# A change to a kernel

A Trainium2 kernel in raw Bass. Each change is traced through the code before it is run; then its result is given, and at the end why.

## The inputs

From the reference program:

~~~python
kernel_name = 'mk_metaformer_d1_conv_nhwc256_r2_9c6d52'
~~~

The reference program's inputs, by name, type and shape:

~~~text
x: float32 [1, 256, 64, 128]
L0_conv_protein_pair: float32 [1, 256, 256, 64]
L0_conv_compound_pair: float32 [1, 64, 64, 64]
L0_conv_z_mask: float32 [1, 256, 64, 1]
L0_conv_ln_w: float32 [128]
L0_conv_ln_b: float32 [128]
L0_conv_lnc_w: float32 [64]
L0_conv_lnc_b: float32 [64]
L0_conv_gate_w: float32 [128, 64]
L0_conv_gate_b: float32 [64]
L0_conv_lin_w: float32 [128, 64]
L0_conv_lin_b: float32 [64]
L0_conv_eg_w: float32 [128, 128]
L0_conv_eg_b: float32 [128]
L0_conv_as_w: float32 [64, 128]
L0_conv_as_b: float32 [128]
L0_ffn_Wr: float32 [128, 8]
L0_ffn_br: float32 [8]
L0_ffn_ln_g: float32 [8, 128]
L0_ffn_ln_b: float32 [8, 128]
L0_ffn_W1: float32 [8, 128, 512]
L0_ffn_b1: float32 [8, 512]
L0_ffn_W2: float32 [8, 512, 128]
L0_ffn_b2: float32 [8, 128]
~~~

## The kernel

This version passes the check below. Parts that the changes do not touch are left out, as marked.

~~~python
import numpy as np
import concourse.bass as bass
from concourse import mybir
from contextlib import ExitStack
f32 = mybir.dt.float32
bf16 = mybir.dt.bfloat16
ALU = mybir.AluOpType
ACT = mybir.ActivationFunctionType
AX = mybir.AxisListType
P = 128
NP, NC, E, C = 256, 64, 128, 64
IC = NP // P
TG = 4
GROUPS = IC * NC // TG
GH = GROUPS // IC
# ... lines 16 to 18 left out
NE, D, H = 8, 128, 512
HC = H // P
NL = NE - 1
NG = 2 * NL
N = NP * NC
RB = 2
TR = RB * P
CAP = N + TR
# ... lines 27 to 29 left out
ROWS = NL * CAP + TR
SCALE = 16.0
ROW = D + 8
# ... lines 33 to 43 stand in the diff
u32 = mybir.dt.uint32
def pipeline(eng, count, unroll, stages, depth=2, before=None, after=None):
    longest = max(max(lag) if isinstance(lag, tuple) else lag for lag, _ in stages)
    peel = -(-(longest + depth) // unroll)
    def step(n, u, top):
        for lag, stage in stages:
            if isinstance(lag, tuple):
                at_work = [not isinstance(n, int) or 0 <= n - l < top for l in lag]
                if any(at_work):
                    stage(n, u, at_work)
                continue
            if isinstance(n, int) and not 0 <= n - lag < top:
                continue
            stage(n - lag, (u - lag) % unroll)
    for n in range(peel * unroll):
        if before and n % unroll == 0:
            before(n)
        step(n, n % unroll, count)
    if after:
        assert after[0] >= count - 1
    with eng.Fori(peel, count // unroll) as t:
        if before:
            before(t * unroll)
        for u in range(unroll):
            step(t * unroll + u, u, count)
    if after and after[0] == count - 1:
        after[1]()
    for n in range(count, count + longest):
        if before and n % unroll == 0:
            before(n)
        step(n, n % unroll, count)
        if after and after[0] == n:
            after[1]()
def wait_reuse(eng, sem, n, depth, base=0):
    if isinstance(n, int) and n < depth:
        if base:
            eng.wait_ge(sem, base)
        return
    eng.wait_ge(sem, n + (base - depth + 1))
def two_lists(eng, stages, before=None):
# ... lines 84 to 103 left out
def build(nc, x, pp, cp, z_mask, ln_w, ln_b, lnc_w, lnc_b, gate_w, gate_b, lin_w, lin_b, eg_w, eg_b,
          as_w, as_b, Wr, br, ffn_g, ffn_b, W1, b1, W2, b2, out, g_dram, row_dram, row2_dram):
    with ExitStack() as ctx:
        def sb(name, shape, dt=f32):
            return ctx.enter_context(nc.sbuf_tensor(name, shape, dt))
# ... lines 109 to 112 left out
        AB = ABz[:, NC:NC + IC * C * NC].rearrange("p (h c j) -> p h c j", h=IC, c=C)
        ABT = sb("ABT", [P, C // 2, P])
        CPz = sb("CPz", [P, C, NC])
        B = sb("B", [P, NC, C])
        CPraw = B
# ... lines 118 to 140 stand in the diff
        xnm, xvv, xrs, xsh = (work[:, a:a + 64].rearrange("p (s t) -> p s t", s=4) for a in (5296, 5360, 5424, 5488))
        Mk = sb("Mk", [P, IC * NC])
        Wz = sb("Wz", [P, 2 * C + E])
        colv = sb("colv", [P, 8])
        asz = sb("asz", [P, 2, E])
        asr = AB[:, 0, 0:2, :].rearrange("p c j -> p (c j)")
        Wr_ident = sb("Wr_ident", [P, NE + P])
        Wrs = Wr_ident[:, 0:NE]
        ident = Wr_ident[:, NE:]
# ... lines 150 to 159 left out
        xk = ABTf[:, 0:2048].rearrange("p (s t e) -> p s t e", s=4, t=TG)
        L = work[:, 3072:3584].rearrange("p (j e) -> p j e", e=NE)
        M1, M2, S1, S2, DL, LT, PA, PB, PT, PID = range(10)
        idx = sb("idx", [P, NC], u32)
        tot = sb("tot", [P, NG], bf16)
        run = sb("run", [P, NG])
        IG = sb("IG", [P, NG])
# ... lines 167 to 171 left out
        tau = sb("tau", [P, 1])
        taui = work[:, 5608:5609].bitcast(i32)
        nti = work[:, 0:2 * NG].bitcast(i32).rearrange("p (v g) -> p v g", v=2)
# ... lines 175 to 186 stand in the diff
                self.oh = take(oh, NE * nj).rearrange("p (j e) -> p j e", e=NE)
                self.rank = take(rank, NG * nj).rearrange("p (g j) -> p g j", g=NG)
                self.ohp = take(ohp, NG * nj // 2).bitcast(bf16).rearrange("p (g j) -> p g j", g=NG)
# ... lines 190 to 195 stand in the diff
        W1s = flat[:, 8192:12288].rearrange("p (e h) -> p e h", e=NE)
        W2s = flat[:, 12288:16384].rearrange("p (e k d) -> p e k d", e=NE, k=HC)
        b1r = CPz[0:1, :, :].rearrange("p c j -> p (c j)")
        ABf = AB[:, :, :, :].rearrange("p h c j -> p (h c j)")
        b2s = ABf[0:1, 0:NE * D]
        b2p = ABf[0:1, 1024:2560].bitcast(bf16).rearrange("p (r n) -> p r n", r=3)
# ... lines 202 to 213 stand in the diff
        gbT = ABf[:, 3200:3216]
        Am = ABf[:, 3328:4352].rearrange("p (e m) -> p e m", e=NE)
        Hf = ABf[:, 0:2 * RB * H].rearrange("p (e q h) -> p e q h", e=2, q=2)
# ... lines 217 to 221 left out
        mean16 = ABf[0:1, 4352:4480]
        ps = [ctx.enter_context(nc.psum_tensor(f"ps{i}", [P, 512], f32)) for i in range(8)]
        S = {n: sem(n) for n in (
# ... lines 225 to 233 stand in the diff
        s = type("S", (), S)
        x_loaded = [sem(f"x_loaded{u}") for u in range(XS)]
        g_stored = [sem(f"g_stored{u}") for u in range(4)]
        g_loaded = [sem(f"g_loaded{u}") for u in range(4)]
        pp_loaded = [sem(f"pp_loaded{u}") for u in range(IC)]
        moved = [sem(f"moved{u}") for u in range(4)]
        scattered = sem("scattered")
        fw_loaded = sem("fw_loaded")
# ... lines 242 to 251 left out
        def _(sp):
# ... lines 253 to 257 left out
            def load_x(n, u):
# ... lines 259 to 265 left out
                if u % 4 == 0:
                    for q in range(2):
                        sp.dma_start(CPraw[q * C:(q + 1) * C, bass.ds(n * 2, 8), :],
                                     cpv[:, bass.ds(n * 2, 8), :]).then_inc(s.cp_loaded, 16)
            for n in range(GROUPS):
                load_x(n, n % XS)
            for h in range(IC):
                if h == 0:
                    for v in range(4):
                        sp.wait_ge(g_stored[v], 16 * (GROUPS // 4))
                else:
# ... lines 277 to 298 stand in the diff
                sp.dma_start(rows_of[NL * CAP:ROWS, :].rearrange("(p b) r -> p b r", b=RB), pad[:, :, 0:width]).then_inc(s.pads_out, 16)
            sp.wait_ge(s.cnt_done, 1)
            for v, (rows_of, width) in enumerate(lists):
                _, counts = nc.values_load_multi_w_load_instructions(nti[0:1, 1, v * NL:(v + 1) * NL], [mybir.EngineType.SP],
                                                                     min_val=0, max_val=N)
                for g in range(NL):
                    sp.dma_start(rows_of[bass.ds(counts[g] + g * CAP, TR), :].rearrange("(p b) r -> p b r", b=RB),
                                 pad[:, :, 0:width]).then_inc(s.pads_out, 16)
            sp.wait_ge(s.f_step, FSTEPS)
            for r in range(3):
                sp.dma_start(b2K[r:r + 1, :], b2p[:, r, :]).then_inc(s.b3f_dma, 16)
# ... lines 310 to 314 left out
            def load_tile(n, u, c, p):
# ... lines 316 to 321 left out
                rows_of, width = lists[p]
# ... lines 323 to 325 left out
        def _(pool):
# ... lines 327 to 337 left out
            pool.affine_select(out=ident[:, :], in_=ident[:, :], compare_op=ALU.not_equal, fill=1.0,
                               base=0, pattern=[[-1, P]], channel_multiplier=1).then_inc(s.p_setup, 1)
# ... lines 340 to 342 left out
            pool.affine_select(out=tri[:, :], in_=tri[:, :], compare_op=ALU.is_ge, fill=0.0,
                               base=-1, pattern=[[1, P]], channel_multiplier=-1).then_inc(s.p_setup, 1)
# ... lines 345 to 360 left out
            rs_x(0, 0)
            for n in range(GROUPS):
                if n % XB == 1 and n // XB + 1 < GROUPS // XB:
# ... lines 364 to 375 stand in the diff
                    if n >= 4:
                        pool.wait_ge(moved[n % 4], 16 * TG * (n // 4))
                    for j in range(TG * n, TG * (n + 1)):
                        pool.indirect_dma_start(row_dram, bass.IndirectOffsetOnAxis(ap=idx[:, j:j + 1], axis=0),
                                                rows[:, j, :], None).then_inc(moved[n % 4], 16)
                def set_keep(b):
                    pool.memset(choices[b].keep, 1.0).then_inc(s.keep_set, 1)
                    pool.wait_ge(s.keep_set, 2 * b + 1)
                    pool.memset(choices[b].keep[:, :, 0:1], 0.0).then_inc(s.keep_set, 1)
                def scatter(j0, j1):
                    for j in range(j0, j1):
# ... lines 387 to 394 stand in the diff
                        move_rows(g)
                    pool.wait_ge(s.blk_done, 2 * PAIRS)
                    set_keep(1)
                    set_keep(2)
# ... lines 399 to 413 stand in the diff
            last_row = pool.to_reg(ROWS - 1)
            def store_tile(n, u, c, p):
                pool.wait_ge(s.y_done, n + 1)
                pool.sem_inc(s.store_next, 1)
                for b in range(RB):
# ... lines 419 to 421 left out
                    else:
                        pool.indirect_dma_start(out_rows, bass.IndirectOffsetOnAxis(ap=Rw[:, u, b, TOK:TOK + 1].bitcast(u32), axis=0),
                                                Rw[:, u, b, 0:D], None, bounds_check=last_token, oob_is_err=False).then_inc(o_stored[u], 16)
# ... lines 425 to 428 left out
        def _(act):
            col = lambda a: a.rearrange("(p o) -> p o", o=1)
# ... lines 431 to 450 left out
            def norm_x(n, u):
# ... lines 452 to 455 left out
                for t in (2, 3):
                    c = u % XB * TG + t
                    i = act.activation(zh[:, u % 2, t, :], xr[:, u, t, :], ACT.Identity, bias=xsh[:, v, c:c + 1],
                                       scale=xrs[:, v, c:c + 1])
# ... lines 460 to 485 left out
            for h in range(IC):
                for m in range(C // 2 // 4):
                    act.wait_ge(s.abT_psum, h * 8 + m + 1)
# ... lines 489 to 495 stand in the diff
                                   ps[2 + m % 4][:, :].rearrange("p (c j) -> p c j", c=8), ACT.Copy).then_inc(s.blk_copied, 1)
                for q in range(PAIRS):
                    if q >= 4 or h:
                        act.wait_ge(s.blk_done, PAIRS * h + q - 3 if q >= 4 else PAIRS * h)
                    act.activation(ppc[:, q % 4, :, :, :], PPb[:, :, :].rearrange("p i (k c) -> p c k i", c=C)[:, 2 * q:2 * q + 2, :, :],
# ... lines 501 to 543 stand in the diff
                        a = act.activation(W2h[:, e, 0, :, :], W2s[:, e, :, :], ACT.Copy, scale=SCALE)
                    a.then_inc(s.w2_high, 1)
                    act.activation(mean16, meanw[0:1, :], ACT.Copy, scale=SCALE)
                    act.wait_ge(s.ft_setup, 1)
                    act.activation(gbT, ps[7][:, 0:2 * NE], ACT.Copy).then_inc(s.gb_kept, 1)
                    act.wait_ge(s.gb_kept, 1)
# ... lines 550 to 556 stand in the diff
            def xT_high(n, u, c, p):
                act.wait_ge(s.xT_psum, n + 1)
                act.activation(xTp[:, u % 5, 0, :], ps[u % 2][:, 0:TR], ACT.Copy).then_inc(s.xT_hi, 1)
# ... lines 560 to 572 left out
        def _(dve):
# ... lines 574 to 576 left out
            def stat_x(b):
                st, m = xstats, xmv
# ... lines 579 to 658 left out
            for q in range(2):
                lo, hi = q * C, (q + 1) * C
                dve.tensor_copy(CPz[lo:hi, q::2, :], CPraw[lo:hi, :, q::2].rearrange("k j c -> k c j")).then_inc(s.cp_done, 1)
            def choose(b):
                h, j0, j1 = BATCHES[b]
                nj, c = j1 - j0, choices[b]
                tails = [TAIL * b]
                def tail(i):
                    i.then_inc(s.tail, 1)
                    tails[0] += 1
                    dve.wait_ge(s.tail, tails[0])
# ... lines 670 to 680 stand in the diff
                    tail(dve.tensor_tensor(c.eqs, L[:, j0:j1, :], bc(c.m12[:, M1 + r, :]), ALU.is_equal))
                    tail(dve.tensor_tensor(c.eqs, c.eqs, k8, ALU.mult))
# ... lines 683 to 695 left out
                for v, group in ((0, PT), (1, PID)):
                    i = dve.tensor_tensor(c.ohp[:, v * NL:(v + 1) * NL, :], c.m12[:, group, :].rearrange("p (o j) -> p o j", o=1).broadcast_to(lj),
                                          over(IG[:, v * NL:(v + 1) * NL], lj), ALU.is_equal)
                tail(i)
                dve.wait_ge(s.keep_set, 2 * b + 2)
                fl = lambda a: a.rearrange("p g j -> p (g j)")
# ... lines 702 to 711 stand in the diff
                dve.tensor_copy(rows[:, j0:j1, TOK:TOK + 1].rearrange("p j o -> p (j o)").bitcast(i32), tokid[:, h, j0:j1])
                dve.tensor_tensor(run[:, :], run[:, :], ps[7][:, 64:64 + NG], ALU.add)
                tail(dve.tensor_tensor(c.base, c.base, ps[7][:, 0:NG], ALU.add))
                if b == len(BATCHES) - 1:
                    dve.tensor_copy(nti[:, 1, :], run[:, :]).then_inc(s.cnt_done, 1)
# ... lines 717 to 720 left out
                if h:
                    for u in range(4):
                        dve.wait_ge(moved[u], 16 * NC // 4)
# ... lines 724 to 726 left out
                dve.wait_ge(s.w_given, b + 1)
                dve.tensor_scalar(rows[:, j0:j1, WLO:WHI + 1], rows[:, j0:j1, WLO:WHI + 1], 1.0 / SCALE, None, ALU.mult).then_inc(s.tail_done, 1)
# ... lines 729 to 801 stand in the diff
                i.then_inc(s.table, 1)
                steps[0] += 1
                dve.wait_ge(s.table, steps[0])
# ... lines 805 to 878 left out
        def _(pe):
# ... lines 880 to 898 left out
            def proj(n, u):
                pe.wait_ge(s.zT_copied, n + 1)
                wait_reuse(pe, s.ab_done, n, 2)
                for t in range(TG):
                    o = ps[2 + 2 * (u % 2) + t // 2][:, (t % 2) * 256:(t % 2) * 256 + 256]
                    i = pe.matmul(o, zT[:, u % 2, t, :], Wz[:, :], start=True, stop=True)
                i.then_inc(s.proj_done, 1)
# ... lines 906 to 912 stand in the diff
                for m in range(C // 2 // 4):
                    if h:
# ... lines 915 to 917 left out
                    if m < 2 and h:
                        pe.wait_ge(s.bT_copied, GH * h)
                    for a in range(4):
# ... lines 921 to 928 stand in the diff
                def beside_zeros(k, c, d):
                    at = NC + (k * C + c) * NC
# ... lines 931 to 933 left out
                for m in range(8):
                    if m >= 4:
                        pe.wait_ge(s.blk_copied, 8 * h + m - 3)
                    elif h:
                        pe.wait_ge(s.as_mul, GH * h)
                        pe.wait_ge(s.x1T_copied, GH * h)
                    for a in range(0, 8, 2):
# ... lines 941 to 943 left out
                        pe.wait_ge(s.pp_copied, PAIRS * h + c // 2 + 1)
                        for d in range(2):
# ... lines 946 to 997 stand in the diff
            def xT(n, u, c, p):
                if p:
# ... lines 1000 to 1062 left out
~~~

## The check

Each version is built for the chip and then run in the instruction-level simulator with its race detector on. The run must end, and the outputs must be finite and agree with the reference within bounds. A version can fail by a data race, a semaphore race, a deadlock, NaN or inf, wrong values, a read of memory that it has not written, or a refusal by the build. The simulator fills memory that was never written with NaN and refuses most reads of bytes that still belong to an earlier tile. The race detector takes semaphore waits and drains, with what follows from them, as order. Queue order serves between TensorE's matmuls and transposes, except in the row-tile case below; on another engine it does not order a compute instruction's write after an earlier compute instruction's read, whatever the distance. It also counts as data races, when nothing orders them, two engines on one PSUM bank and 32-partition quadrant, reads included; two matmuls from different row tiles of one tiling mode into one bank and quadrant; and two Pool instructions in which different Q7 cores both read or both write the same 16 partitions, the cores being counted from each operand's start partition. A wait on an engine's compute instruction covers its earlier compute instructions. Most reads of SBUF or PSUM bytes last written under another tensor's name are refused, padding included.

## Change 1, to the kernel above

~~~diff
--- before.py
+++ after.py
@@ -33,11 +33,11 @@
 R1, RS, SH, WLO, WHI, TOK, POS = range(D, D + 7)
 XN = ROW
 ROW2 = ROW + D
-X1LAG = 4
-STEPS = GH + X1LAG
-SPLIT = 28
+HEAD = 4
+SPLIT = 32
 BATCHES = ((0, 0, NC), (1, 0, SPLIT), (1, SPLIT, NC))
-AHEAD = 7
+AHEAD = 10
+MAGIC = float(0x5F3759DF)
 BIG = 3.0e38
 f16 = mybir.dt.float16
 i32 = mybir.dt.int32
@@ -118,23 +118,17 @@
         rows = sb("rows", [P, NC, ROW])
         xr = rows[:, :, :].rearrange("p j r -> p (j r)")[:, 0:XS * TG * E].rearrange("p (s t e) -> p s t e", s=XS, t=TG)
         work = sb("work", [P, 5632])
+        bh = work[:, 0:512].rearrange("p (s e) -> p s e", s=2)
+        bT = work[:, 1024:1536].rearrange("p (s e) -> p s e", s=2)
+        bst = work[:, 512:896].rearrange("p (j v) -> p j v", v=6)
+        x1st = work[:, 1536:1920].rearrange("p (j v) -> p j v", v=6)
         zh = work[:, 0:1024].rearrange("p (s t e) -> p s t e", s=2, t=TG)
         zT = work[:, 1024:2048].rearrange("p (s t e) -> p s t e", s=2, t=TG)
         ppc = work[:, 0:2048].rearrange("p (s d k i) -> p s d k i", s=4, d=2, k=IC)
         x1T = work[:, 2048:3072].rearrange("p (s t e) -> p s t e", s=2, t=TG)
         sg = work[:, 2048:5120].rearrange("p (s t w) -> p s t w", s=4, t=TG)
         gr = work[:, 3584:5632].rearrange("p (s t e) -> p s t e", s=4, t=TG)
-        stats_ = sb("stats", [P, 96])
-        mv_ = sb("mv", [P, 80])
-        vv_ = sb("vv", [P, 24])
-        rs_ = sb("rs", [P, 24])
-        shift_ = sb("shift", [P, 8])
-        stats2 = stats_[:, :].rearrange("p (s t v) -> p s t v", s=2, t=2 * TG)
-        mv2 = mv_[:, :].rearrange("p (s v t) -> p s v t", s=2, v=5)
-        vv2, rs2 = (a[:, :].rearrange("p (s t) -> p s t", s=2) for a in (vv_, rs_))
-        shift2 = shift_[:, :].rearrange("p (s t) -> p s t", s=2)
-        rsm_ = sb("rsm", [P, 8])
-        rsm2 = rsm_[:, :].rearrange("p (s t) -> p s t", s=2)
+        bsc = sb("bsc", [P, 2, NC])
         half = sb("half", [P, XB * TG])
         xstats = work[:, 5120:5216].rearrange("p (t v) -> p t v", t=XB * TG)
         xmv = work[:, 5216:5296].rearrange("p (v t) -> p v t", v=5)
@@ -175,12 +169,13 @@
         ntf = work[:, 64:64 + 8 * NG].rearrange("p (v g) -> p v g", v=8)
         Q = work[:, 320:328]
         gbM = sb("gbM", [2 * NE, 2 * NE])
-        TAIL, FSTEPS = 25, 16
+        STATS = 16
+        TAIL, FSTEPS = STATS + 23, 16
         EL = 4
         first_row = work[0:1, 512:512 + 2 * TP].bitcast(i32)
         experts = work[0:1, 768:768 + EL + 2 * TP + RING].bitcast(i32)
         class Choice:
-            def __init__(self, space, nj, eqs, oh, rank, ohp, keep, m12, base):
+            def __init__(self, space, nj, eqs, oh, rank, ohp, keep, m12, base, stat):
                 def take(start, size):
                     return space[:, start:start + size]
                 self.eqs = take(eqs, NE * nj).rearrange("p (j e) -> p j e", e=NE)
@@ -190,6 +185,7 @@
                 self.keep = take(keep, NG * nj // 2).bitcast(bf16).rearrange("p (g j) -> p g j", g=NG)
                 self.m12 = take(m12, 10 * nj).rearrange("p (v j) -> p v j", v=10)
                 self.base = take(base, NG)
+                self.stat = take(stat, 11 * nj)
         flat = PPb[:, :, :].rearrange("p a b -> p (a b)")
         W1h = flat[:, 0:4096].bitcast(f16).rearrange("p (e r h) -> p e r h", e=NE, r=2)
         W2h = flat[:, 4096:8192].bitcast(f16).rearrange("p (e r k d) -> p e r k d", e=NE, r=2, k=HC)
@@ -202,12 +198,15 @@
         b2K = ABf[:, 2560:3072].bitcast(bf16)
         nk = NG * SPLIT // 2
         at = 4480 + 2 * NE * SPLIT
-        choices = [Choice(work, NC, 2048, 2560, 2048, 2944, 4224, 3584, 4672),
-                   Choice(ABf, SPLIT, 4480, 4480 + NE * SPLIT, at, at + 2 * nk, at + 3 * nk, at + 4 * nk, at + 4 * nk + 10 * SPLIT),
-                   Choice(work, NC - SPLIT, 0, 512, 1024, 2816, 3712, 4608, 5376)]
-        at += 4 * nk + 10 * SPLIT + NG
+        choices = [Choice(work, NC, 2048, 2560, 2048, 2944, 4224, 3584, 4672, 4704),
+                   Choice(ABf, SPLIT, 4480, 4480 + NE * SPLIT, at, at + 2 * nk, at + 3 * nk, at + 4 * nk, at + 4 * nk + 10 * SPLIT,
+                          at + 4 * nk + 10 * SPLIT + NG),
+                   Choice(work, NC - SPLIT, 0, 512, 1024, 2816, 3712, 4608, 5376, 3584)]
+        at += 4 * nk + 21 * SPLIT + NG
         choices[2].keep = ABf[:, at:at + NG * (NC - SPLIT) // 2].bitcast(bf16).rearrange("p (g j) -> p g j", g=NG)
         at += NG * (NC - SPLIT) // 2
+        choices[2].stat = ABf[:, at:at + 11 * (NC - SPLIT)]
+        at += 11 * (NC - SPLIT)
         pad = ABf[:, at:at + RB * ROW2].rearrange("p (b r) -> p b r", b=RB)
         assert at + RB * ROW2 <= IC * C * NC
         gbn = ABf[0:2 * NE, 3072:3200]
@@ -225,9 +224,9 @@
             "w_loaded u_loaded v_setup p_setup t_setup cp_loaded cp_done "
             "x_normP x_normA norm_step x_shift x_prod x_stat x_aggr x_var x_rs zT_psum zT_copied proj_done sig_done ab_done "
             "abT_psum abT_copied pp_copied blk_done blk_copied "
-            "stat_done aggr w_var var_done rs_done b_step b_ready b_norm bT_psum bT_copied as_done as_mul x1_done "
-            "x1T_psum x1T_copied x1_kept logit_psum logit_done "
-            "rs_kept tail w_given rank_psum keep_set tail_done "
+            "b_step b_ready b_norm bT_psum bT_copied as_done as_mul x1_done x1_stat "
+            "x1T_psum x1T_copied logit_psum logit_done "
+            "tail w_given rank_psum keep_set tail_done "
             "table Q_done tbl_psum cnt_done tbl_done pads_out pad_set "
             "gbM_step f_step ft_setup gb_kept am_done w1_high w2_high b3f_dma "
             "store_next xn_done xT_psum xT_hi xT_lo y_psum y_done".split())}
@@ -277,22 +276,22 @@
                     sp.wait_ge(s.tail_done, 1)
                 sp.wait_ge(s.blk_done, PAIRS * (h + 1))
                 def load_gates(n, u):
-                    wait_reuse(sp, s.x1_kept, n, 4, GH * h)
-                    wait_reuse(sp, s.x1T_psum, n, 4, GH * h)
+                    wait_reuse(sp, s.x1_done, n, 4, GH * h)
                     sp.dma_start(gr[:, u, :, :].rearrange("p t e -> p (t e)"),
                                  g4[:, bass.ds(n + GH * h, 1), :].rearrange("p a q -> p (a q)")).then_inc(g_loaded[u], 16)
                     sp.dma_start(xk[:, u, :, :].rearrange("p t e -> p (t e)"),
                                  xg[h:h + 1, :, bass.ds(n, 1), :].rearrange("h p n q -> p (h n q)")).then_inc(g_loaded[u], 16)
-                def next_half(n, u):
+                for n in range(GH):
+                    load_gates(n, n % 4)
                     if h == 0:
                         pp_piece(1, n)
-                pipeline(sp, GH, 4, [(0, load_gates), (0, next_half)], depth=4)
-            sp.dma_start(W1s, W1.rearrange("e d h -> d e h")).then_inc(fw_loaded, 16)
-            sp.dma_start(W2s, W2.rearrange("e (k p) d -> p e k d", p=P)).then_inc(fw_loaded, 16)
-            sp.dma_start(b1r, b1.rearrange("(o e) d -> o (e d)", o=1)).then_inc(fw_loaded, 16)
-            sp.dma_start(gbn[0:NE, :], ffn_g).then_inc(fw_loaded, 16)
-            sp.dma_start(gbn[NE:, :], ffn_b).then_inc(fw_loaded, 16)
-            sp.dma_start(b2s, b2.rearrange("(o e) d -> o (e d)", o=1)).then_inc(fw_loaded, 16)
+                    if h == 1 and n == GH // 2:
+                        sp.dma_start(W1s, W1.rearrange("e d h -> d e h")).then_inc(fw_loaded, 16)
+                        sp.dma_start(W2s, W2.rearrange("e (k p) d -> p e k d", p=P)).then_inc(fw_loaded, 16)
+                        sp.dma_start(b1r, b1.rearrange("(o e) d -> o (e d)", o=1)).then_inc(fw_loaded, 16)
+                        sp.dma_start(gbn[0:NE, :], ffn_g).then_inc(fw_loaded, 16)
+                        sp.dma_start(gbn[NE:, :], ffn_b).then_inc(fw_loaded, 16)
+                        sp.dma_start(b2s, b2.rearrange("(o e) d -> o (e d)", o=1)).then_inc(fw_loaded, 16)
             sp.wait_ge(s.pad_set, 2)
             lists = ((row_dram, ROW), (row2_dram, ROW2))
             for rows_of, width in lists:
@@ -364,12 +363,6 @@
                     rs_x(n // XB + 1, n // XB + 1)
                 norm_x(n, n % XS)
             for h in range(IC):
-                def power(i, u, at_work):
-                    lo, hi = 0 if at_work[0] else TG, 3 * TG if at_work[1] else TG
-                    pool.wait_ge(s.var_done, i + (1 + STEPS * h))
-                    if not isinstance(i, int) or i < GH + 2:
-                        wait_reuse(pool, s.b_norm, i, 2, GH * h)
-                    pool.tensor_tensor(rs2[:, u % 2, lo:hi], vv2[:, u % 2, lo:hi], half[:, 0:hi - lo], ALU.pow).then_inc(s.rs_done, 1)
                 def move_rows(n):
                     if n == 0:
                         pool.wait_ge(s.tail_done, 1)
@@ -387,8 +380,7 @@
                         pool.indirect_dma_start(row_dram, bass.IndirectOffsetOnAxis(ap=idx[:, j:j + 1], axis=0),
                                                 rows[:, j, :], None).then_inc(scattered, 16)
                 if h == 0:
-                    pipeline(pool, GH, 2, [((0, X1LAG), power)])
-                    pool.wait_ge(s.tail, 12)
+                    pool.wait_ge(s.tail, 1)
                     set_keep(0)
                 else:
                     for g in range(AHEAD):
@@ -399,15 +391,10 @@
                     pool.memset(pad[:, :, :], 0.0).then_inc(s.pad_set, 1)
                     pool.wait_ge(s.pad_set, 1)
                     pool.memset(pad[:, :, TOK:POS + 1].bitcast(i32), 1 << 20).then_inc(s.pad_set, 1)
-                    for i in range(STEPS):
-                        power(i, i % 2, [i < GH, i >= X1LAG])
-                        if i % 2 == 0 and AHEAD + i // 2 < GH:
-                            move_rows(AHEAD + i // 2)
-                        if i == GH:
-                            pool.wait_ge(s.tail_done, 2)
-                        if i >= GH:
-                            scatter(TG * (i - GH), TG * (i - GH + 1))
-                    scatter(TG * X1LAG, SPLIT)
+                    for g in range(AHEAD, GH):
+                        move_rows(g)
+                    pool.wait_ge(s.tail_done, 2)
+                    scatter(0, SPLIT)
                     pool.wait_ge(s.tail_done, 3)
                     scatter(SPLIT, NC)
             last_token = pool.to_reg(N - 1)
@@ -489,7 +476,16 @@
                     act.activation(ABT[:, 4 * m:4 * m + 4, :].rearrange("p a i -> p (a i)"), ps[m % 2][:, :], ACT.Copy).then_inc(s.abT_copied, 1)
                 if h == 0:
                     act.wait_ge(s.cp_done, 2)
+                def weights(b):
+                    _, j0, j1 = BATCHES[b]
+                    act.wait_ge(s.tail, TAIL * b + STATS + 15)
+                    for col, scale in ((WLO, 1.0), (WHI, -1.0)):
+                        a = act.activation(rows[:, j0:j1, col:col + 1].rearrange("p j o -> p (j o)"), choices[b].m12[:, DL, :],
+                                           ACT.Sigmoid, scale=scale)
+                    a.then_inc(s.w_given, 1)
                 act.wait_ge(pp_loaded[h], 16 * 16)
+                if h:
+                    act.wait_ge(s.tail, 1)
                 def blk_copy(m):
                     act.wait_ge(s.blk_done, PAIRS * h + 4 * m + 4)
                     act.activation(B[:, :, 8 * m:8 * m + 8].rearrange("p j c -> p c j"),
@@ -501,43 +497,40 @@
                                    ACT.Copy).then_inc(s.pp_copied, 1)
                     if q >= 6 and q % 4 == 2:
                         blk_copy(q // 4 - 1)
+                        if h and q == 10:
+                            weights(0)
                 blk_copy(PAIRS // 4 - 1)
-                def await_norm(n, u):
-                    act.wait_ge(s.b_ready, n + (1 + GH * h))
-                    wait_reuse(act, s.bT_psum, n, 2, GH * h)
-                def bT_copy(n, u):
-                    act.wait_ge(s.bT_psum, n + (1 + GH * h))
-                    wait_reuse(act, s.as_done, n, 2, GH * h)
-                    act.activation(zT[:, u % 2, 0:2, :].rearrange("p t e -> p (t e)"), ps[u % 2][:, 0:256], ACT.Copy).then_inc(s.bT_copied, 1)
-                def norm_b(n, u):
-                    w = u % 2
+                g0 = GH * h
+                def norm_b(n):
+                    act.wait_ge(s.b_ready, 2 * h + (1 if n < HEAD else 2))
+                    wait_reuse(act, s.bT_psum, n, 2, g0)
                     for t in range(TG):
-                        i = act.activation(zh[:, w, 0:2, :].rearrange("p a e -> p (a e)")[:, t * C:(t + 1) * C],
-                                           B[:, bass.ds(n * TG + t, 1), :].rearrange("p a c -> p (a c)"), ACT.Identity,
-                                           bias=shift2[:, w, t:t + 1], scale=rsm2[:, w, t:t + 1])
+                        j = n * TG + t
+                        i = act.activation(bh[:, n % 2, t * C:(t + 1) * C], B[:, j, :], ACT.Identity, bias=bsc[:, 1, j:j + 1], scale=bsc[:, 0, j:j + 1])
                     i.then_inc(s.b_norm, 1)
-                def await_logit(n, u):
-                    act.wait_ge(s.logit_psum, n + (1 + GH * h))
-                def x1T_copy(n, u):
-                    act.wait_ge(s.x1T_psum, n + (1 + GH * h))
-                    wait_reuse(act, s.logit_psum, n, 2, GH * h)
-                    if h:
-                        act.wait_ge(moved[u], (n // 4) * (16 * TG) + 16 * TG)
-                    act.activation(x1T[:, u % 2, :, :].rearrange("p t e -> p (t e)"), ps[4 + u % 2][:, :], ACT.Copy).then_inc(s.x1T_copied, 1)
-                    act.activation(rows[:, bass.ds(n * TG, TG), 0:D], gr[:, u, :, :], ACT.Copy).then_inc(s.x1_kept, 1)
-                def logit_copy(n, u):
-                    act.activation(L[:, bass.ds(n * TG, TG), :], ps[6][:, :].rearrange("p (t e) -> p t e", t=TG)[:, :, 0:NE],
+                def bT_copy(n):
+                    act.wait_ge(s.bT_psum, n + (1 + g0))
+                    wait_reuse(act, s.as_done, n, 2, g0)
+                    act.activation(bT[:, n % 2, :], ps[n % 2][:, 0:256], ACT.Copy).then_inc(s.bT_copied, 1)
+                def x1T_copy(n):
+                    act.wait_ge(s.x1T_psum, n + (1 + g0))
+                    wait_reuse(act, s.logit_psum, n, 2, g0)
+                    act.activation(x1T[:, n % 2, :, :].rearrange("p t e -> p (t e)"), ps[4 + n % 2][:, :], ACT.Copy).then_inc(s.x1T_copied, 1)
+                def logit_copy(n):
+                    act.wait_ge(s.logit_psum, n + (1 + g0))
+                    act.activation(L[:, n * TG:(n + 1) * TG, :], ps[6][:, :].rearrange("p (t e) -> p t e", t=TG)[:, :, 0:NE],
                                    ACT.Copy).then_inc(s.logit_done, 1)
-                def weights(b):
-                    _, j0, j1 = BATCHES[b]
-                    act.wait_ge(s.tail, TAIL * b + 15)
-                    for col, scale in ((WLO, 1.0), (WHI, -1.0)):
-                        a = act.activation(rows[:, j0:j1, col:col + 1].rearrange("p j o -> p (j o)"), choices[b].m12[:, DL, :],
-                                           ACT.Sigmoid, scale=scale)
-                    a.then_inc(s.w_given, 1)
-                pipeline(act, GH, 4, [(0, await_norm), (1, bT_copy), (0, norm_b),
-                                      (6, await_logit), (4, x1T_copy), (6, logit_copy)],
-                         after=(GH - 1, lambda: weights(1)) if h else None)
+                for t in range(GH + 4):
+                    if t < GH:
+                        norm_b(t)
+                    if 0 <= t - 1 < GH:
+                        bT_copy(t - 1)
+                    if 0 <= t - 3 < GH:
+                        x1T_copy(t - 3)
+                    if 0 <= t - 4:
+                        logit_copy(t - 4)
+                    if h and t == SPLIT // TG + 5:
+                        weights(1)
                 if h:
                     act.wait_ge(fw_loaded, 16 * 6)
                     for e in range(NE):
@@ -550,7 +543,7 @@
                     for e in range(NE):
                         a = act.activation(Am[:, e, :], ident[:, :], ACT.Identity, bias=gbT[:, NE + e:NE + e + 1], scale=gbT[:, e:e + 1])
                     a.then_inc(s.am_done, 1)
-                weights(2 * h)
+                    weights(2)
             for e in range(NE):
                 act.wait_ge(s.ft_setup, e + 2)
                 act.activation(W1h[:, e, 0, :], ps[e % 4][:, :], ACT.Copy).then_inc(s.w1_high, 1)
@@ -670,11 +663,32 @@
                 over = lambda a, shape: a.rearrange("p (t o) -> p t o", o=1).broadcast_to(shape)
                 k8 = K8[:, :].rearrange("p (o e) -> p o e", o=1).broadcast_to([P, nj, NE])
                 bc = lambda a: over(a, [P, nj, NE])
+                dve.wait_ge(s.x1_stat, GH * h + j1 // TG)
+                sc = c.stat[:, 0:3 * nj].rearrange("p (v j) -> p v j", v=3)
+                v, y, hv, sq = (c.stat[:, a * nj:(a + 2) * nj].rearrange("p (v j) -> p v j", v=2) for a in (3, 5, 7, 9))
+                st = x1st[:, j0:j1, :]
+                dve.tensor_tensor(sc[:, 0, :], st[:, :, 1], st[:, :, 4], ALU.add)
+                dve.tensor_tensor(sc[:, 1, :], st[:, :, 1], st[:, :, 4], ALU.subtract)
+                tail(dve.tensor_tensor(sc[:, 2, :], st[:, :, 2], st[:, :, 5], ALU.add))
+                dve.tensor_scalar(sc[:, 0, :], sc[:, 0, :], -0.5, None, ALU.mult)
+                tail(dve.tensor_tensor(sc[:, 1, :], sc[:, 1, :], sc[:, 1, :], ALU.mult))
+                tail(dve.scalar_tensor_tensor(sc[:, 2, :], sc[:, 1, :], D / 4.0, sc[:, 2, :], ALU.mult, ALU.add))
+                dve.tensor_scalar(v[:, 0, :], sc[:, 2, :], 1.0 / D, 1e-5, ALU.mult, ALU.add)
+                tail(dve.tensor_scalar(v[:, 1, :], sc[:, 2, :], (1.0 + 1e-5) / D, 1e-10, ALU.mult, ALU.add))
+                dve.tensor_scalar(hv, v, -0.5, None, ALU.mult)
+                tail(dve.tensor_scalar(y.bitcast(i32), v.bitcast(i32), 1, None, ALU.arith_shift_right))
+                tail(dve.tensor_scalar(y.bitcast(i32), y.bitcast(i32), -1.0, MAGIC, ALU.mult, ALU.add))
+                for _ in range(3):
+                    tail(dve.tensor_tensor(sq, y, y, ALU.mult))
+                    tail(dve.tensor_tensor(sq, sq, hv, ALU.mult))
+                    tail(dve.scalar_tensor_tensor(y, sq, 1.5, y, ALU.add, ALU.mult))
+                sh, dv = (rows[:, j0:j1, q:q + 1].rearrange("p j o -> p (j o)") for q in (SH, RS))
+                dve.tensor_scalar(dv, y[:, 1, :], 1.0, None, ALU.mult)
+                tail(dve.tensor_tensor(sc[:, 0, :], sc[:, 0, :], y[:, 1, :], ALU.mult))
+                assert tails[0] == TAIL * b + STATS
+                dve.tensor_scalar(sh, sc[:, 0, :], 1.0, None, ALU.add)
                 dve.wait_ge(s.logit_done, GH * h + j1 // TG)
-                dve.wait_ge(s.x1T_copied, GH * h + j1 // TG)
-                dve.wait_ge(s.x1_kept, GH * h + j1 // TG)
-                dve.wait_ge(s.rs_kept, GH * h + j1 // TG)
-                tail(dve.tensor_tensor(L[:, j0:j1, :], L[:, j0:j1, :], bc(rows[:, j0:j1, R1:R1 + 1].rearrange("p j o -> p (j o)")), ALU.mult))
+                tail(dve.tensor_tensor(L[:, j0:j1, :], L[:, j0:j1, :], bc(y[:, 0, :]), ALU.mult))
                 tail(dve.tensor_tensor(L[:, j0:j1, :], L[:, j0:j1, :], brb[:, :].rearrange("p (o e) -> p o e", o=1).broadcast_to([P, nj, NE]), ALU.add))
                 for r in range(2):
                     tail(dve.tensor_reduce(c.m12[:, M1 + r, :], L[:, j0:j1, :], AX.X, ALU.max))
@@ -702,10 +716,7 @@
                 tail(dve.tensor_tensor_scan(fl(c.rank), fl(c.keep), fl(c.ohp), 0.0, ALU.mult, ALU.add))
                 tail(dve.tensor_copy(tot[:, :], c.rank[:, :, nj - 1:nj].rearrange("p g o -> p (g o)")))
                 dve.tensor_scalar(c.base, IG[:, :], float(CAP), -1.0, ALU.mult, ALU.add)
-                sh, dv = (rows[:, j0:j1, q:q + 1].rearrange("p j o -> p (j o)") for q in (SH, RS))
-                tail(dve.tensor_tensor(sh, sh, dv, ALU.mult))
                 dve.tensor_tensor(c.base, c.base, run[:, :], ALU.add)
-                tail(dve.tensor_scalar(sh, sh, -1.0, 1.0, ALU.mult, ALU.add))
                 dve.wait_ge(s.rank_psum, b + 1)
                 if h == 0:
                     dve.memset(rows[:, :, POS + 1:], 0.0)
@@ -729,73 +740,64 @@
             for h in range(IC):
                 dve.wait_ge(s.blk_copied, 8 * h + 8)
                 g0 = GH * h
-                def statistics(i, u, at_work):
-                    w = u % 2
-                    lo, hi = 0 if at_work[0] else TG, 2 * TG if at_work[1] else TG
-                    if at_work[0]:
-                        for t in range(TG):
-                            b = dve.bn_stats(stats2[:, w, t, :], B[:, bass.ds(i * TG + t, 1), :].rearrange("p a c -> p (a c)"))
-                    if at_work[1]:
-                        dve.wait_ge(s.x1_done, i + (1 + g0 - X1LAG))
-                        for t in range(TG):
-                            b = dve.bn_stats(stats2[:, w, TG + t, :], gr[:, (u - X1LAG) % 4, t, :])
-                    b.then_inc(s.stat_done, 1)
-                    if not isinstance(i, int) or 2 <= i < GH + 2:
-                        dve.wait_ge(s.b_ready, i + (g0 - 1))
-                    if not isinstance(i, int) or i >= X1LAG + 2:
-                        dve.wait_ge(s.rs_kept, i + (g0 - X1LAG - 1))
-                    dve.wait_ge(s.stat_done, i + (1 + STEPS * h))
-                    st, m = stats2[:, w, lo:hi, :], mv2[:, w, :, lo:hi]
-                    dve.tensor_tensor(m[:, 1, :], st[:, :, 1], st[:, :, 4], ALU.add)
-                    dve.tensor_tensor(m[:, 2, :], st[:, :, 1], st[:, :, 4], ALU.subtract)
-                    dve.tensor_tensor(m[:, 4, :], st[:, :, 2], st[:, :, 5], ALU.add).then_inc(s.aggr, 1)
-                    dve.wait_ge(s.aggr, i * 2 + (1 + 2 * STEPS * h))
-                    dve.tensor_scalar(m[:, 0, :], m[:, 1, :], 0.5, None, ALU.mult)
-                    dve.tensor_tensor(m[:, 3, :], m[:, 2, :], m[:, 2, :], ALU.mult).then_inc(s.aggr, 1)
-                    dve.wait_ge(s.aggr, i * 2 + (2 + 2 * STEPS * h))
-                    m = mv2[:, w, :, :]
-                    for at, part, width in ((at_work[0], slice(0, TG), C), (at_work[1], slice(TG, 2 * TG), D)):
-                        if at:
-                            a = dve.scalar_tensor_tensor(m[:, 1, part], m[:, 3, part], width / 4.0, m[:, 4, part], ALU.mult, ALU.add)
-                    a.then_inc(s.w_var, 1)
-                    dve.wait_ge(s.w_var, i + (1 + STEPS * h))
-                    if at_work[0]:
-                        a = dve.tensor_scalar(vv2[:, w, 0:TG], m[:, 1, 0:TG], 1.0 / C, 1e-5, ALU.mult, ALU.add)
-                    if at_work[1]:
-                        dve.tensor_scalar(vv2[:, w, TG:2 * TG], m[:, 1, TG:], 1.0 / D, 1e-5, ALU.mult, ALU.add)
-                        a = dve.tensor_scalar(vv2[:, w, 2 * TG:], m[:, 1, TG:], (1.0 + 1e-5) / D, 1e-10, ALU.mult, ALU.add)
-                    a.then_inc(s.var_done, 1)
-                def deviations(i, u, at_work):
-                    w = (u - 1) % 2
-                    dve.wait_ge(s.rs_done, i + STEPS * h)
-                    if at_work[1] and h:
-                        dve.wait_ge(moved[(u - X1LAG - 1) % 4], (i - X1LAG - 1) // 4 * (16 * TG) + 16 * TG)
-                    if at_work[1]:
-                        at = bass.ds((i - X1LAG - 1) * TG, TG)
-                        dve.tensor_scalar(rows[:, at, R1:RS + 1].rearrange("p t v -> p v t"),
-                                          rs2[:, w, TG:].rearrange("p (v t) -> p v t", v=2), 1.0, None, ALU.mult)
-                        dve.tensor_scalar(rows[:, at, SH:SH + 1].rearrange("p t o -> p (t o)"), mv2[:, w, 0, TG:], 1.0, None,
-                                          ALU.mult).then_inc(s.rs_kept, 1)
-                    if at_work[0]:
-                        if not isinstance(i, int) or i >= 3:
-                            dve.wait_ge(s.b_norm, i + (g0 - 2))
-                        elif h:
-                            dve.wait_ge(s.b_norm, g0)
-                        mask = Mk[:, bass.ds((i - 1) * TG + GH * TG * h, TG)]
-                        dve.tensor_tensor(rsm2[:, w, :], rs2[:, w, 0:TG], mask, ALU.mult).then_inc(s.b_step, 1)
-                        dve.wait_ge(s.b_step, (i - 1) * 2 + (1 + 2 * GH * h))
-                        dve.scalar_tensor_tensor(shift2[:, w, :], mv2[:, w, 0, 0:TG], -1.0, rsm2[:, w, :], ALU.mult, ALU.mult).then_inc(s.b_step, 1)
-                        dve.wait_ge(s.b_step, (i - 1) * 2 + (2 + 2 * GH * h))
-                        dve.tensor_tensor(shift2[:, w, :], shift2[:, w, :], mask, ALU.add).then_inc(s.b_ready, 1)
-                def gate_b(n, u4):
+                steps = [0]
+                def bstep(i):
+                    i.then_inc(s.b_step, 1)
+                    steps[0] += 1
+                    dve.wait_ge(s.b_step, steps[0] + h * 2 * 18)
+                def stat_b(j0, j1):
+                    for j in range(j0, j1):
+                        i = dve.bn_stats(bst[:, j, :], B[:, j, :])
+                    return i
+                def scale_b(j0, j1, i):
+                    nj = j1 - j0
+                    st = bst[:, j0:j1, :]
+                    m1, m2, m4, y = (work[:, a:a + nj] for a in (896, 960, 1920, 1984))
+                    hv, sq = (work[:, a:a + nj] for a in (512, 560))
+                    mask = Mk[:, GH * TG * h + j0:GH * TG * h + j1]
+                    bstep(i)
+                    dve.tensor_tensor(m1, st[:, :, 1], st[:, :, 4], ALU.add)
+                    dve.tensor_tensor(m2, st[:, :, 1], st[:, :, 4], ALU.subtract)
+                    bstep(dve.tensor_tensor(m4, st[:, :, 2], st[:, :, 5], ALU.add))
+                    dve.tensor_scalar(m1, m1, -0.5, None, ALU.mult)
+                    bstep(dve.tensor_tensor(m2, m2, m2, ALU.mult))
+                    bstep(dve.scalar_tensor_tensor(m4, m2, C / 4.0, m4, ALU.mult, ALU.add))
+                    bstep(dve.tensor_scalar(m4, m4, 1.0 / C, 1e-5, ALU.mult, ALU.add))
+                    dve.tensor_scalar(hv, m4, -0.5, None, ALU.mult)
+                    bstep(dve.tensor_scalar(y.bitcast(i32), m4.bitcast(i32), 1, None, ALU.arith_shift_right))
+                    bstep(dve.tensor_scalar(y.bitcast(i32), y.bitcast(i32), -1.0, MAGIC, ALU.mult, ALU.add))
+                    for _ in range(3):
+                        bstep(dve.tensor_tensor(sq, y, y, ALU.mult))
+                        bstep(dve.tensor_tensor(sq, sq, hv, ALU.mult))
+                        bstep(dve.scalar_tensor_tensor(y, sq, 1.5, y, ALU.add, ALU.mult))
+                    bstep(dve.tensor_tensor(bsc[:, 0, j0:j1], y, mask, ALU.mult))
+                    bstep(dve.tensor_tensor(m1, m1, bsc[:, 0, j0:j1], ALU.mult))
+                    dve.tensor_tensor(bsc[:, 1, j0:j1], m1, mask, ALU.add).then_inc(s.b_ready, 1)
+                def gate_b(n):
                     dve.wait_ge(s.as_done, n + (1 + g0))
-                    dve.wait_ge(g_loaded[u4], (n // 4) * 32 + (32 + 32 * 4 * h))
-                    v = ps[2 + u4 % 2][:, :].rearrange("p (t e) -> p t e", t=TG)
-                    dve.tensor_tensor(gr[:, u4, :, :], v, gr[:, u4, :, :], ALU.mult).then_inc(s.as_mul, 1)
+                    dve.wait_ge(g_loaded[n % 4], (n // 4) * 32 + (32 + 32 * 4 * h))
+                    v = ps[2 + n % 2][:, :].rearrange("p (t e) -> p t e", t=TG)
+                    dve.tensor_tensor(gr[:, n % 4, :, :], v, gr[:, n % 4, :, :], ALU.mult).then_inc(s.as_mul, 1)
+                    if h:
+                        dve.wait_ge(moved[n % 4], (n // 4) * (16 * TG) + 16 * TG)
                     dve.wait_ge(s.as_mul, n + (1 + g0))
-                    dve.tensor_tensor(gr[:, u4, :, :], gr[:, u4, :, :], xk[:, u4, :, :], ALU.add).then_inc(s.x1_done, 1)
-                pipeline(dve, GH, 4, [(X1LAG, gate_b), ((0, X1LAG), statistics), ((1, X1LAG + 1), deviations)],
-                         after=(GH, lambda: choose(1)) if h else None)
+                    dve.tensor_tensor(rows[:, n * TG:(n + 1) * TG, 0:D], gr[:, n % 4, :, :], xk[:, n % 4, :, :], ALU.add).then_inc(s.x1_done, 1)
+                    dve.wait_ge(s.x1_done, n + (1 + g0))
+                    for t in range(TG):
+                        i = dve.bn_stats(x1st[:, n * TG + t, :], rows[:, n * TG + t, 0:D])
+                    i.then_inc(s.x1_stat, 1)
+                if h:
+                    dve.wait_ge(s.b_norm, GH)
+                scale_b(0, HEAD * TG, stat_b(0, HEAD * TG))
+                stat_b(16, 32)
+                gate_b(0)
+                stat_b(32, 48)
+                gate_b(1)
+                scale_b(HEAD * TG, NC, stat_b(48, NC))
+                for n in range(2, GH):
+                    gate_b(n)
+                    if h and n == SPLIT // TG + 2:
+                        choose(1)
                 choose(2 * h)
             steps = [0]
             def step(i):
@@ -906,7 +908,7 @@
             pipeline(pe, GROUPS, 4, [(0, zT_x), (1, proj)])
             pe.wait_ge(s.ab_done, GROUPS)
             def ranks(b):
-                pe.wait_ge(s.tail, TAIL * b + 18)
+                pe.wait_ge(s.tail, TAIL * b + STATS + 18)
                 pe.matmul(ps[7][:, 0:NG], tri[:, :], tot[:, :], start=True, stop=True)
                 pe.matmul(ps[7][:, 64:64 + NG], allone[:, :], tot[:, :], start=True, stop=True).then_inc(s.rank_psum, 1)
             for h in range(IC):
@@ -921,8 +923,6 @@
                         c = 2 * (4 * m + a)
                         i = pe.transpose(ps[m % 2][:, a * P:(a + 1) * P], AB[:, h, c:c + 2, :].rearrange("p c j -> p (c j)"), ident[:, :])
                     i.then_inc(s.abT_psum, 1)
-                if h:
-                    ranks(0)
                 pe.wait_ge(s.abT_copied, h * 8 + 8)
                 pe.wait_ge(s.cp_done, 2)
                 whole = NC + IC * C * NC + NC
@@ -946,52 +946,66 @@
                             for k in range(IC):
                                 i = pe.matmul(o, ppc[:, c // 2 % 4, d, k, :], beside_zeros(k, c + d, d), start=False, stop=(d == 1 and k == IC - 1))
                         i.then_inc(s.blk_done, 1)
+                    if h and m == 1:
+                        ranks(0)
                 pe.wait_ge(s.blk_copied, 8 * h + 8)
                 g0 = GH * h
-                def bT(n, u):
+                def b_trans(n):
                     pe.wait_ge(s.b_norm, n + (1 + g0))
                     wait_reuse(pe, s.bT_copied, n, 2, g0)
                     for a in range(2):
-                        i = pe.transpose(ps[u % 2][:, a * P:(a + 1) * P], zh[:, u % 2, a, :], ident[:, :])
+                        i = pe.transpose(ps[n % 2][:, a * P:(a + 1) * P], bh[:, n % 2, a * P:(a + 1) * P], ident[:, :])
                     i.then_inc(s.bT_psum, 1)
-                def as_mm(n, u):
+                def as_mm(n):
                     pe.wait_ge(s.bT_copied, n + (1 + g0))
-                    if not (isinstance(n, int) and n < 2):
+                    if n >= 2:
                         pe.wait_ge(s.as_mul, n + (g0 - 1))
                     for a in range(2):
-                        o = ps[2 + u % 2][:, a * 256:(a + 1) * 256]
-                        i = pe.matmul(o, zT[:, u % 2, a, :], asz[:, :, :].rearrange("p a e -> p (a e)"), start=True, stop=True)
+                        o = ps[2 + n % 2][:, a * 256:(a + 1) * 256]
+                        i = pe.matmul(o, bT[:, n % 2, a * P:(a + 1) * P], asz[:, :, :].rearrange("p a e -> p (a e)"), start=True, stop=True)
                     i.then_inc(s.as_done, 1)
-                def x1T_mm(n, u):
+                def x1T_mm(n):
                     pe.wait_ge(s.x1_done, n + (1 + g0))
                     wait_reuse(pe, s.x1T_copied, n, 2, g0)
                     for t in range(TG):
-                        i = pe.transpose(ps[4 + u % 2][:, t * P:(t + 1) * P], gr[:, u, t, :], ident[:, :])
+                        i = pe.transpose(ps[4 + n % 2][:, t * P:(t + 1) * P], rows[:, n * TG + t, 0:D], ident[:, :])
                     i.then_inc(s.x1T_psum, 1)
-                def logit(n, u):
+                def logit(n):
                     pe.wait_ge(s.x1T_copied, n + (1 + g0))
                     wait_reuse(pe, s.logit_done, n, 1, g0)
                     for t in range(TG):
-                        i = pe.matmul(ps[6][:, t * P:(t + 1) * P], x1T[:, u % 2, t, :], Wr_ident[:, 0:P], start=True, stop=True)
+                        i = pe.matmul(ps[6][:, t * P:(t + 1) * P], x1T[:, n % 2, t, :], Wr_ident[:, 0:P], start=True, stop=True)
                     i.then_inc(s.logit_psum, 1)
-                pipeline(pe, GH, 4, [(0, bT), (1, as_mm), (3, x1T_mm), (5, logit)],
-                         after=(GH - 1, lambda: ranks(1)) if h else None)
+                for t in range(GH + 4):
+                    if t < GH:
+                        b_trans(t)
+                    if 0 <= t - 1 < GH:
+                        as_mm(t - 1)
+                    if 0 <= t - 3 < GH:
+                        x1T_mm(t - 3)
+                    if 0 <= t - 4:
+                        logit(t - 4)
+                    if h and t == SPLIT // TG + 5:
+                        ranks(1)
                 if h:
                     pe.wait_ge(fw_loaded, 16 * 6)
                     pe.matmul(ps[7][:, 0:2 * NE], gbn, gbM[:, :], start=True, stop=True).then_inc(s.ft_setup, 1)
                     pe.wait_ge(s.gb_kept, 1)
                 if h:
                     ranks(2)
+            def fold(e):
+                pe.matmul(ps[e % 4][:, :], Am[:, e, :], W1s[:, e, :], start=True, stop=False)
+                pe.matmul(ps[e % 4][:, :], mean16, b1r[:, e * H:(e + 1) * H], start=False, stop=True).then_inc(s.ft_setup, 1)
+            pe.wait_ge(s.am_done, 1)
+            for e in range(4):
+                fold(e)
             pe.wait_ge(s.Q_done, 1)
             for k in range(4):
                 i = pe.matmul(ps[6][0:1, k * P:(k + 1) * P], Q[:, k:k + 1], ident[:, :], start=True, stop=True)
             i.then_inc(s.tbl_psum, 1)
-            pe.wait_ge(s.am_done, 1)
-            for e in range(NE):
-                if e >= 4:
-                    pe.wait_ge(s.f_step, 2 + e - 4)
-                pe.matmul(ps[e % 4][:, :], Am[:, e, :], W1s[:, e, :], start=True, stop=False)
-                pe.matmul(ps[e % 4][:, :], mean16, b1r[:, e * H:(e + 1) * H], start=False, stop=True).then_inc(s.ft_setup, 1)
+            for e in range(4, NE):
+                pe.wait_ge(s.f_step, 2 + e - 4)
+                fold(e)
             pe.wait_ge(s.f_step, FSTEPS)
             pe.wait_ge(s.b3f_dma, 48)
             pe.wait_ge(s.tbl_done, 1)
~~~

### Trace

1. Hunks in order.
- Constants: X1LAG and STEPS go; HEAD=4, SPLIT=32, AHEAD=10, MAGIC.
- `work` views bh 0:512, bst 512:896, bT 1024:1536, x1st 1536:1920; new tensor bsc; stats/mv/rs tensors dropped.
- TAIL = STATS+23 = 39; Choice gains `stat`; offsets in ABf move.
- Semaphores x1_kept, rs_kept and var_done go; x1_stat arrives.
- SP: the gate loop is unrolled and weight loads move to h=1, n=8.
- Pool: `power` removed, set_keep(0) waits tail 1, moves and scatters reordered.
- ACT: norm_b, bT, x1T and logit loops unrolled; weights moved.
- DVE choose: statistics and Newton rsqrt inside; R1/RS/SH handling changed. DVE loop: stat_b, scale_b, gate_b writing x1 into `rows`.
- PE: ranks(0) after m==1, ranks(1) at t=13, fold ahead of the table.

2. Does the tail count agree? New tails in choose: sc2 (1), square (2), stt (3), v1 (4), shift (5), magic (6), nine Newton tails (15), sc0 product (16). That equals STATS, and the assertion holds. The two `sh` tails after `tot` were removed, so 25-2+16 = 39 = TAIL. The waits at 15 and 18 precede the removed tails, so +STATS is right. Per scale_b: 1, m4 2, m2 3, stt 4, affine 5, shift 6, magic 7, Newton 16, bsc0 17, m1 18. Two calls give 36 = `h * 2 * 18`. Both counts agree.

3. ABf space. at = 4480+512 = 4992. Choice 1 uses 4*224+21*32+14 = 1582, to 6574; choice 2 keep 224 to 6798; stat 352 to 7150; pad 2*264 = 528 to 7678, below 8192. Choice 0 stat is 4704..5408, over gr slots 2 and 3. Those are read by DVE adds, and choose(0) first waits `x1_stat` 16, issued after the x1_done waits. Next h=1 gate loads wait `tail_done` 1. Ordered.

4. Scratch in scale_b. The second call writes m1 (896..944) after the first call's last read of m1, which only has a b_ready increment. Could that write pass the read? The second call opens with `bstep(i)`, a wait on a later DVE instruction, which covers the earlier one. hv 512..560 and sq 560..608 lie below bst column 16 at 608, and columns 0..15 have been consumed. No overlap remains live.

5. ppc (work 0:2048) at h=1 against x1st, bT and y. ACT's new `act.wait_ge(s.tail, 1)` covers the three reads of st, since the third carries the tail. DVE had by then passed as_done 16, so PE's bT reads are over. B is rewritten by blk_copy only after ACT's own norm reads came back through bT_psum. That order holds.

6. Deadlock near choose(1). DVE stops after gate_b(10), wanting x1_stat 24, logit_done 24, rank_psum 2 and w_given 2. PE at t=13 does as_mm(12), which needs as_mul 16+11: gate_b(10) supplies it. x1T_mm(10) needs x1_done 27, supplied. logit(9) needs logit_done 25 from ACT t=12. Then ranks(1). ACT at t=13 needs bT_psum for n=12 and logit_psum for n=9, then weights(1). No cycle. At the start, gate_b(0) and gate_b(1) come before the second scale_b; they need only norm_b(0..2), with n<HEAD. ranks(0) after m=1 needs pp_copied up to q=7, while ACT blocks on tail for `weights(0)` only at q=10, and its wait before the q loop is for tail 1, which DVE reaches without ranks(0). No cycle there either.

7. SP weight loads at h=1, n=8. W1s and W2s lie in PPb, and b1r in CPz. SP passed `blk_done` 64, and PE's blocks need all pp copies. Closed for the printed readers. x1_done alone now guards gr and xk: the add reads both, and PE now reads `rows` instead. Closed.

8. `rows` writers after the change. The old deviations wrote `rows[:, at, R1:RS + 1]` and SH. The new gate_b writes `0:D`; choose writes `for q in (SH, RS)`; weights writes WLO and WHI; TOK is a tensor_copy; the memset is `POS + 1:`, i.e. column 135. POS belongs to the computation in left-out lines. Who writes column R1 = 128 now? No printed line does. The only printed line that read it by name, the L scaling, now uses `y[:, 0, :]`, so the column was abandoned.

9. Is column 128 still read? `pool.indirect_dma_start(row_dram, ..., rows[:, j, :], None)` moves all 136 columns, in move_rows and in scatter. So every row still carries R1 to DRAM.

10. Could the x staging view have written those bytes? xr covers flat 0:XS*512. XS is left out, but `c = u % XB * TG + t` with u = n % XS needs XS to be a multiple of XB. xstats has 96 = 6*16 columns, so XB*TG = 16 and XB = 4. rows holds 64*136 = 8704 columns, so XS*512 ≤ 8704 and XS ≤ 16, ending at 8192 at most. For j=60 the R1 byte column is 60*136+128 = 8288, beyond it; so are j=61..63 (8424, 8560, 8696). At least these four are never written by x either. They are read when move_rows(15) moves j=60..63 (earlier with a smaller XS).

11. Could a left-out line initialise R1? The old code filled it for every token and cleared only column 135 separately, so no earlier initialisation was needed. Nothing printed hints at one, but lines 717 to 720 and 724 to 726 are unseen.

12. Remaining places. fold(0..3) before the table uses ps0..3; PE has waited DVE's tail for ranks(2) and `am_done`, so earlier readers are finished. gate_b at h=1 waits moved[n%4] at (n//4)*64+64 before overwriting rows. Operands of the shift and magic steps are SBUF int32 views on VectorE, computed in fp32 apart from the raw shift; rounding of the seed only costs bits that three Newton steps recover.

13. Forecast. Orderings, counts and spaces close. The fault standing is the unwritten R1 column inside full-row moves: met on every schedule at the latest at Pool's move_rows(15), as a read of never-written bytes. A NaN report is the second possibility, should the copy itself not be refused; an unseen initialising line is the only escape.

Verdict before the run: it reads memory that it has not written, or goes out of bounds (chance of passing: 21 in 100).

### Result

The version failed with a data race.

~~~text
RaceCondition: Single-core race (core 0)
READ(work) without proper synchronization with prior op WRITE(work) which is DVE instruction #601, but this READ is only synchronized with DVE instructions through #600.
Prior Instruction I-4725 : DVE TensorScalarPtr wait:S[tail]>=34 out=[dt.float32@work_set+4672:[[5632, 128], [1, 14]]] in=[dt.float32@IG_set:[[14, 128], [1, 14]], 16640, -1] op0=AluOpType.mult reverse0=False op1=AluOpType.add reverse1=False apply_transpose=False is_tensor_scalar_addr=False is_scalar_tensor_tensor=False is_tensor_tensor_scan=False negate_second_output=False 
Current Instruction I-4726 : DVE TensorTensor out=[dt.float32@work_set+4672:[[5632, 128], [1, 14]]] in=[dt.float32@work_set+4672:[[5632, 128], [1, 14]], dt.float32@run_set:[[14, 128], [1, 14]]] op=AluOpType.add 
~~~

## Trying a fix

DVE #601 writes `c.base` of batch 0 (work 4672, 14 columns) behind the wait for tail 34, the `tot` copy. The next instruction adds `run` to it without a wait, ordered only through #600. The change removed the tail after the `sh` product that stood between them, and the second `sh` tail that ordered this add before the `ps[7]` add; `rank_psum` follows only tail 34. Two waits are needed. Putting the write before the scan's tail and the add before the `tot` copy's tail supplies both, also before the `run` update, and leaves TAIL 39 true. The other loss is step 9's: column R1 has no printed writer, yet `move_rows` reads it. One copy of both rows of `y` into R1:RS + 1 fills it.

~~~diff
--- before.py
+++ after.py
@@ -683,6 +683,6 @@
                     tail(dve.tensor_tensor(sq, sq, hv, ALU.mult))
                     tail(dve.scalar_tensor_tensor(y, sq, 1.5, y, ALU.add, ALU.mult))
-                sh, dv = (rows[:, j0:j1, q:q + 1].rearrange("p j o -> p (j o)") for q in (SH, RS))
-                dve.tensor_scalar(dv, y[:, 1, :], 1.0, None, ALU.mult)
+                sh = rows[:, j0:j1, SH:SH + 1].rearrange("p j o -> p (j o)")
+                dve.tensor_scalar(rows[:, j0:j1, R1:RS + 1].rearrange("p j v -> p v j"), y, 1.0, None, ALU.mult)
                 tail(dve.tensor_tensor(sc[:, 0, :], sc[:, 0, :], y[:, 1, :], ALU.mult))
                 assert tails[0] == TAIL * b + STATS
@@ -714,8 +714,8 @@
                 dve.wait_ge(s.keep_set, 2 * b + 2)
                 fl = lambda a: a.rearrange("p g j -> p (g j)")
+                dve.tensor_scalar(c.base, IG[:, :], float(CAP), -1.0, ALU.mult, ALU.add)
                 tail(dve.tensor_tensor_scan(fl(c.rank), fl(c.keep), fl(c.ohp), 0.0, ALU.mult, ALU.add))
+                dve.tensor_tensor(c.base, c.base, run[:, :], ALU.add)
                 tail(dve.tensor_copy(tot[:, :], c.rank[:, :, nj - 1:nj].rearrange("p g o -> p (g o)")))
-                dve.tensor_scalar(c.base, IG[:, :], float(CAP), -1.0, ALU.mult, ALU.add)
-                dve.tensor_tensor(c.base, c.base, run[:, :], ALU.add)
                 dve.wait_ge(s.rank_psum, b + 1)
                 if h == 0:
~~~

Each step on `c.base` now follows a tail wait that covers the one before, in all three batches, and no tail is added, so the waits at STATS + 15 and STATS + 18 and the assertion stay true. The base columns are apart from rank, ohp, keep and stat. R1 gets its old value with RS, behind the same waits. The first fault stopped the run in batch 0, so a later race or a left-out count may still show. Chance of passing: 69 in 100.

The patched version passed the check.

The run confirms that the reordered `c.base` steps close the race and that no later check fails; the patched version was not run on a chip. This cures the race without an added tail. The R1 hunk was never tested alone, so its need is unproven; it restores a write that the change had dropped. R1 holds the same quantity as before, now computed by Newton steps instead of `ALU.pow`.

## Why change 1 failed

The deciding rule comes from the check and the message: DVE queue order does not order a read after a write. A tail wait covers every earlier DVE instruction, so in the passing kernel the two `sh` tails protected the `c.base` steps although they belonged to other arithmetic.

The Trainium skill's VectorE page agrees: a same-engine read-after-write without a semaphore was measured stale on trn2, in about the last 32 bf16 columns. The adjacent 14-column pair is exposed, so a chip would likely be harmed (not run).

The trace in hindsight. Step 2 is true but stopped short: "The two `sh` tails after `tot` were removed, so 25-2+16 = 39 = TAIL." The count is right, but what each wait had ordered was not listed. The diff keeps the two `c.base` lines, with a deleted `tail(...)` between them, so the bare write and read were visible before the run.

No later step visited `c.base`. Step 12 skipped it, and step 13's "Orderings, counts and spaces close" is therefore false. Its forecast, a read of never-written bytes, is not what the run reported.

Steps 8 to 11 found another likely fault: no printed line writes column R1, while full rows are moved. The patched version writes it again beside RS, so whether the failing version would have been refused there was not run. It could not have come first, since `move_rows(0)` waits for `tail_done` 1, which batch 0 raises after the raced read.

To carry over. When a change deletes an instruction that carried a semaphore step and wait, list which neighbouring writes and reads that wait ordered, besides recounting the constants. A correct count does not show that a kept write and read on VectorE are still separated.
